# A change to a kernel

A Trainium2 kernel in raw Bass. Each change is traced through the code before it is run; then its result is given, and at the end why.

## The inputs

From the reference program:

~~~python
kernel_name = 'mk_adj_ffn_d2_adj_r2_eb9c73'
~~~

The reference program's inputs, by name, type and shape:

~~~text
x: float32 [4096, 128]
adj: float32 [4096, 4096]
L0_gnn_W: float32 [128, 128]
L0_gnn_b: float32 [128]
L0_ffn_W_in: float32 [128, 644]
L0_ffn_conv_w: float32 [384, 4]
L0_ffn_conv_b: float32 [384]
L0_ffn_dt_bias: float32 [4]
L0_ffn_A_log: float32 [4]
L0_ffn_D: float32 [4]
L0_ffn_norm_w: float32 [256]
L0_ffn_W_out: float32 [256, 128]
L0_ffn_W_lin: float32 [128, 128]
L0_ffn_b_lin: float32 [128]
L1_gnn_x2: float32 [4096, 128]
L1_gnn_eps1: float32 [1]
L1_gnn_eps2: float32 [1]
L1_gnn_W1: float32 [3, 128, 128]
L1_gnn_b1: float32 [3, 128]
L1_gnn_W2: float32 [3, 128, 128]
L1_gnn_b2: float32 [3, 128]
L1_gnn_Wm: float32 [128, 256]
L1_gnn_bm: float32 [128]
L1_ffn_Wr: float32 [128, 8]
L1_ffn_br: float32 [8]
L1_ffn_W1: float32 [8, 128, 128]
L1_ffn_b1: float32 [8, 128]
L1_ffn_g1: float32 [8, 128]
L1_ffn_be1: float32 [8, 128]
L1_ffn_m1: float32 [8, 128]
L1_ffn_v1: float32 [8, 128]
L1_ffn_W2: float32 [8, 128, 128]
L1_ffn_b2: float32 [8, 128]
L1_ffn_g2: float32 [8, 128]
L1_ffn_be2: float32 [8, 128]
L1_ffn_m2: float32 [8, 128]
L1_ffn_v2: float32 [8, 128]
L1_ffn_Wo: float32 [8, 128, 128]
L1_ffn_bo: float32 [8, 128]
~~~

## The kernel

This version passes the check below. Parts that the changes do not touch are left out, as marked.

~~~python
from contextlib import ExitStack
import concourse.bass as bass
from concourse import mybir
ALU = mybir.AluOpType
ACT = mybir.ActivationFunctionType
AX_X = mybir.AxisListType.X
F32 = mybir.dt.float32
F16 = mybir.dt.float16
BF16 = mybir.dt.bfloat16
T = 4096
D = 128
P = 128
NT = T // P
BT = 512
NB = T // BT
C = BT // P
GJ = 2
G = NT // GJ
SLOTS = 8
NBUF = 4
DI, DS, NH, HD = 256, 64, 4, 64
TAPS = 4
E = 8
LN_EPS, RMS_EPS, BN_EPS = 1e-5, 1e-5, 1e-3
KINDS = ["FQ" * 8, "FVFQFQFQFQFVFVFV", "VVQVVVQVQVQVVVQV"]
CHUNK_FILL = (1, 0, 1, 1, 1, 1, 0)
EXPERT_FILL = (1, 1, 0, 1, 0, 0, 1, 1, 1, 0)
SUMS = G // 2
EARLY = G - 2
LEAD = 4
SPLITS = [sum(k != "F" for k in kinds) for kinds in KINDS]
assert all(n % NBUF == 0 for n in SPLITS) and all(k[-1] != "F" for k in KINDS)
_WIDTHS = [
    ("ident", P), ("barred", P), ("last", P), ("ones", P),
    ("g0_b", D), ("bm", D), ("b_lin", D), ("br", E),
    ("conv_w", 3 * TAPS), ("conv_b", 3), ("skip", 2), ("norm_w", 2), ("eps1", 1), ("eps2", 1),
    ("mlp1_b", 3), ("mlp2_b", 3),
    ("g1", E), ("be1", E), ("m1", E), ("v1", E), ("b1", E),
    ("g2", E), ("be2", E), ("m2", E), ("v2", E), ("b2", E),
    ("a_log", 1), ("dt_bias", 1), ("pick", NH), ("bo", D),
    ("g0_w", D), ("w_in", 2 * DI + 2 * DS + NH), ("w_out_t", DI), ("w_lin", D),
    ("mlp1_w", 3 * D), ("mlp2_w", 3 * D), ("wm", 2 * D), ("wr", E),
    ("ew1", E * D), ("ew2", E * D), ("ewo", E * D),
]
COL, _at = {}, 0
for _name, _w in _WIDTHS:
    COL[_name] = (_at, _at + _w)
    _at += _w
PARAMS = _at
def ts(i, n):
    return bass.ts(i, n)
def wait(eng, sem, value):
    if isinstance(value, int) and value <= 0:
        return
    eng.wait_ge(sem, value)
def build(nc, x_in, x2_in, adj_in, par_in, out):
    with ExitStack() as ctx:
        def sb(name, shape):
            return ctx.enter_context(nc.sbuf_tensor(name, shape, F32))
        def sbt(name, shape, dtype):
            return ctx.enter_context(nc.sbuf_tensor(name, shape, dtype))
        def bank(name):
            return ctx.enter_context(nc.psum_tensor(name, [P, BT], F32))
        def sem(name):
            return ctx.enter_context(nc.semaphore(name))
# ... lines 66 to 102 left out
        dt_row = wide[0:NH, 6]
        da_row = sb("da_row", [NH, BT])
        mid = sbt("mid", [NH, BT], BF16)
        rows = sbt("rows", [P, BT], BF16)
        pick = sbt("pick", [P, NH, P], BF16)
        unpick = sbt("unpick", [P, NH, P], BF16)
        ident16 = sbt("ident16", [P, P], BF16)
        barred = sbt("barred", [P, P], BF16)
        acum = work[0:NH, 6]
        cols = sb("cols", [P, 2, C, NH])
        dec = sb("dec", [P, 3, C * NH])
        dece = sb("dece", [P, 3, C * NH])
        decay = [sb(f"decay{i}", [P, NH, P]) for i in range(2)]
        xt = [sb(f"xt{i}", [P, DI + DS]) for i in range(2)]
        xdt = [sb(f"xdt{i}", [P, DI]) for i in range(2)]
        xdd = [sb(f"xdd{i}", [P, DI]) for i in range(2)]
        y = [sb(f"y{i}", [P, DI]) for i in range(2)]
        y2 = [sb(f"y2{i}", [P, DI]) for i in range(2)]
        y_t = [sb(f"y_t{i}", [P, DI]) for i in range(2)]
        ssq = sb("ssq", [P, C])
        msq = sb("msq", [P, C])
        rms = sb("rms", [P, C])
        state = sb("state", [DS, DI])
        lg = sb("lg", [P, 3, C, E])
# ... lines 127 to 130 left out
        h2 = [wide[:, 5 + i] for i in range(2)]
        def pc(name, lo=0, hi=None, rows=P):
            a, b = COL[name]
            return par[0:rows, a + lo:(a + hi if hi is not None else b)]
        def as_halves(t):
            return t[:].bitcast(F16).rearrange("p t (k d) -> p t k d", k=2)
# ... lines 137 to 145 left out
        par_loaded = sem("par_loaded")
        experts_loaded = sem("experts_loaded")
        ew1_split = sem("ew1_split")
        x_loaded = sem("x_loaded")
        x_rest_loaded = sem("x_rest_loaded")
        x2_loaded = sem("x2_loaded")
        x2_split = sem("x2_split")
        rows_set = sem("rows_set")
        adj_loaded = [sem(f"adj_loaded{q}") for q in range(SLOTS)]
        adj_used = sem("adj_used")
        split_used = sem("split_used")
        hi_done = sem("hi_done")
        lo_done = {"V": sem("lo_done_v"), "Q": sem("lo_done_q")}
        adj_summed = sem("adj_summed")
        out_stored = sem("out_stored")
        consts_set = sem("consts_set")
        prep_pe = sem("prep_pe")
        prep_dve = sem("prep_dve")
        prep_act = sem("prep_act")
        prep_pool = sem("prep_pool")
        ln_stats, ln_aggr, ln_var, ln_rstd, ln_norm = (sem(n) for n in ("ln_stats", "ln_aggr", "ln_var", "ln_rstd", "ln_norm"))
        names0 = "xt_ps deg_ps sup_ps mlp_ps mg_ps z_sb xt_sb h part colsum sup deg mg dis s32 shi slo sx sf".split()
        p0 = {n: sem("p0_" + n) for n in names0}
        names1 = ("z_sb zt_ps x1 xt_ps xt_sb proj_ps zp_ps xbc dtact dtexp dtln dtrow scan zs conv carry act cols_ps cols "
                  "end_ps dec dece xT_ps xT rb_ps ee gt_ps m rest mid rows xdt xdd y_ps y0 y y2 ssq rv rms yT_ps yT o_ps "
                  "x2 x1b st_ps stmul st fhi flo").split()
        p1 = {n: sem("p1_" + n) for n in names1}
        names2 = ("z_sb mlp_ps h mg_ps xm x3 xt_ps xt_sb xt_hi xt_lo gl_ps lg mx sub ex sum rcp gate gt_ps gt_sb gb_ps gb "
                  "w1_ps h1 w2_ps h2 wo_ps acc").split()
        p2 = {n: sem("p2_" + n) for n in names2}
        holds = []
        def hold(engine):
            at = len(holds)
            holds.append(at)
            o = spare[:, at:at + 1]
            if engine is nc.gpsimd:
                engine.tensor_tensor(o, neg_half[:, 0:1], neg_half[:, 1:2], ALU.add)
            else:
                engine.tensor_copy(o, neg_half[:, 0:1])
        def counted(ph, b, q, kinds):
            before = sum(NB * sum(k in kinds for k in KINDS[i]) for i in range(ph))
            return before + b * sum(k in kinds for k in KINDS[ph]) + sum(k in kinds for k in KINDS[ph][:q + 1])
        def strip_loaded(ph, b, q):
            return 16 * ((ph * NB + b) * (G // SLOTS) + q // SLOTS + 1)
        def wait_strip_freed(eng, ph, b, q):
            kind = KINDS[ph][q]
            if kind == "F":
                wait(eng, adj_used, counted(ph, b, q, "F"))
            else:
                wait(eng, lo_done[kind], counted(ph, b, q, kind))
            if ph == 0:
                wait(eng, adj_summed, G // 2 * b + q // 2 + 1)
        def block_done(ph, b):
            return counted(ph, b, G - 1, "VQ")
        def buffer(ph, q):
            return (counted(ph, 0, q, "VQ") - 1) % NBUF
        def make_hi(act, ph, b, lo, hi):
            for q in range(lo, hi):
                if KINDS[ph][q] == "F":
                    continue
                wait(act, adj_loaded[q % SLOTS], strip_loaded(ph, b, q))
                wait(act, split_used, counted(ph, b, q, "VQ") - NBUF)
                nc.scalar.activation(halves[:, buffer(ph, q), 0], ring[:, q % SLOTS], ACT.Copy).then_inc(hi_done, 1)
        def make_lo(eng, kind, ph, b, lo, hi):
            for q in range(lo, hi):
                if KINDS[ph][q] != kind:
                    continue
                wait(eng, adj_loaded[q % SLOTS], strip_loaded(ph, b, q))
                wait(eng, hi_done, counted(ph, b, q, "VQ"))
                eng.tensor_tensor(halves[:, buffer(ph, q), 1], ring[:, q % SLOTS], halves[:, buffer(ph, q), 0],
                                  ALU.subtract).then_inc(lo_done[kind], 1)
        block = ctx.enter_context(nc.Block())
        @block.sync
        def _(sp):
            featv = feat[:].rearrange("p (s e j) d -> p s e j d", e=2, j=GJ)
            stagev = x2_stage
            def load(ph, b):
                for q in range(G):
# ... lines 224 to 229 left out
                    sp.dma_start(ring[:, q % SLOTS], adj_in[b, q]).then_inc(adj_loaded[q % SLOTS], 16)
                    if ph == 0 and isinstance(b, int) and q == 0:
                        for j in range(GJ):
                            sp.dma_start(featv[:, :, 0, j], x2_in[0, j]).then_inc(x2_loaded, 16)
# ... lines 234 to 239 left out
        def _(pe):
            def mm(o, l, r, start=True, stop=True, **k):
                return nc.tensor.matmul(o, l, r, start=start, stop=stop, **k)
# ... lines 243 to 262 left out
            def transposes(src, dst, n, done):
                for c in range(n):
                    ins = nc.tensor.transpose(dst[:, c * P:(c + 1) * P], src(c), ident)
                ins.then_inc(done, 1)
            def iter0(b, here, before):
# ... lines 268 to 273 left out
                if here:
                    adjacency(0, b, 0, 1, feat, feat16, p0["z_sb"])
                    if isinstance(b, int) and b == 0:
                        pe.wait_ge(x2_split, 4)
                    adjacency(0, b, 1, 4, feat, feat16, None)
                    if isinstance(b, int) and b == 0:
                        pe.wait_ge(par_loaded, 16)
                    wait(pe, ln_norm, 4 * (b + 1))
                    transposes(lambda c: xhat[:, c, :], tr_ps, C, p0["xt_ps"])
                for l in range(3):
# ... lines 284 to 290 left out
                    if here:
                        adjacency(0, b, 4 * l + 4, 4 * l + (8 if l < 2 else 6), feat, feat16, None)
                    if here and l == 0:
                        wait(pe, p0["xt_sb"], b + 1)
                        wait(pe, p0["sup"], b)
# ... lines 296 to 309 left out
                ins = mm(b6[:, k * P:(k + 1) * P], pc("w_out_t", k * P, (k + 1) * P), pc("w_lin"))
            ins.then_inc(prep_pe, 1)
            iter0(1, True, True)
            with pe.Fori(2, NB) as b:
                iter0(b, True, True)
            iter0(NB, False, True)
            pe.wait_ge(p0["sf"], NB)
            pe.wait_ge(p0["slo"], NB)
            pe.wait_ge(p0["mg"], NB)
            pe.wait_ge(rows_set, 5)
            pe.wait_ge(prep_dve, 7)
            pe.wait_ge(prep_pool, 8)
            def chunk_scores(a, c):
                n = C * a + c
                wait(pe, p1["act"], 4 * a + 4)
                wait(pe, p1["xT"], n)
                if c == 0:
                    wait(pe, p1["xbc"], 3 * a + 3)
                cc = slice(c * P, (c + 1) * P)
                for k in range(2):
                    nc.tensor.transpose(b4[:, k * P:(k + 1) * P], xs[k][:, cc], ident)
                nc.tensor.transpose(b4[:, DI:DI + DS], bs[:, cc], pc("ident", 0, DS, rows=DS)).then_inc(p1["xT_ps"], 1)
                wait(pe, p1["ee"], n)
                wait(pe, p1["dec"], 3 * a + 3)
                wait(pe, p1["rows"], 3 * a + 3)
                mm(b5[:].rearrange("p (h l) -> p h l", h=NH), ident16[:], barred[:].unsqueeze(1).broadcast_to([P, NH, P]),
                   skip_group_check=True)
                for h in range(NH):
                    mm(b5[:, h * P:(h + 1) * P], pick[:, h, :], rows[:, cc], start=False, stop=False, skip_group_check=True)
                    ins = mm(b5[:, h * P:(h + 1) * P], rows[:, cc], unpick[:, h, :], start=False, stop=(h == NH - 1),
                             skip_group_check=True)
                ins.then_inc(p1["rb_ps"], 1)
                wait(pe, p1["m"], n)
                mm(b2[:, 0:P], bs[:, cc], cs[:, cc]).then_inc(p1["gt_ps"], 1)
            def chunk_outputs(a, c):
                n = C * a + c
                i = c % 2
                cc = slice(c * P, (c + 1) * P)
                wait(pe, p1["xdd"], n + 1)
                wait(pe, p1["st"], n)
                mm(b3[0:DS, 0:DI], xt[i][:, DI:DI + DS], xdd[i][:]).then_inc(p1["st_ps"], 1)
                wait(pe, p1["y"], n)
                wait(pe, p1["zs"], 2 * a + 2)
                mm(b6[:, DI:2 * DI], cs[:, cc], state[:], skip_group_check=True)
                for k in range(2):
                    mm(b6[:, k * P:(k + 1) * P], xs[k][:, cc], skip_d[:, k, :], start=False, stop=False,
                       skip_group_check=True)
                wait(pe, p1["m"], n + 1)
                wait(pe, p1["xdt"], n + 1)
                for h in range(NH):
                    ins = mm(b6[:, h * HD:(h + 1) * HD], decay[i][:, h, :], xdt[i][:, h * HD:(h + 1) * HD],
                             start=False, stop=(h == NH - 1), skip_group_check=True)
                ins.then_inc(p1["y_ps"], 1)
            def chunk_turn(a, c):
                n = C * a + c
                wait(pe, p1["y2"], n + 1)
                wait(pe, p1["yT"], n)
                for k in range(2):
                    ins = nc.tensor.transpose(b7[:, k * P:(k + 1) * P], y2[c % 2][:, k * P:(k + 1) * P], ident)
                ins.then_inc(p1["yT_ps"], 1)
            def chunk_project(a, c):
                n = C * a + c
                wait(pe, p1["yT"], n + 1)
                wait(pe, p1["x2"], n)
                for k in range(2):
                    ins = mm(tr_ps[:, 0:D], y_t[c % 2][:, k * P:(k + 1) * P], w_ol[:, k, :], start=(k == 0), stop=(k == 1))
                ins.then_inc(p1["o_ps"], 1)
            def iter1(b, here, before):
                a = b - 1
                seam = isinstance(b, int) and b == NB
                def fill(lo, hi):
                    if here:
                        adjacency(1, b, lo, hi, sup, sup16, p1["z_sb"])
                    elif seam:
                        for q in range(lo, min(hi, EARLY)):
                            pe.wait_ge(p1["flo"], q // 2 + 1)
                            adjacency(2, 0, q, q + 1, feat, feat16, None)
                if before:
                    wait(pe, p1["z_sb"], b)
                    wait(pe, p1["yT"], C * a)
                    transposes(lambda c: z_t[:, c * P:(c + 1) * P], b7, C, p1["zt_ps"])
                fill(0, 5)
# ... lines 392 to 396 left out
                if before:
                    wait(pe, p1["xt_sb"], b)
                    wait(pe, p1["ee"], C * a)
                    mm(b5[0:NH, :], pc("w_in", 2 * DI + 2 * DS, 2 * DI + 2 * DS + NH), xhat_t[:]).then_inc(p1["proj_ps"], 1)
                    wait(pe, p1["m"], C * a)
                    wait(pe, p1["st"], C * a)
                    wait(pe, p1["xT"], C * a)
                    for k, bk in enumerate((b2, b3, b4)):
                        mm(bk[:], pc("w_in", DI + k * P, DI + (k + 1) * P), xhat_t[:]).then_inc(p1["proj_ps"], 1)
# ... lines 406 to 413 left out
                if before:
                    wait(pe, p1["scan"], C * b)
                    wait(pe, p1["dtact"], 2 * b)
                    mm(b5[:, BT - 1:BT], ident, pc("ones", 0, 1))
# ... lines 418 to 423 left out
                if before:
                    wait(pe, p1["cols"], b)
                    mm(b5[:, 0:C * NH], pc("last"), cols[:, 0, :, :].rearrange("p c h -> p (c h)")).then_inc(p1["end_ps"], 1)
                fill(10, 11)
                at = 11
# ... lines 429 to 449 left out
            def expert_in(a, e):
                n = E * a + e
                wait(pe, p2["h1"], n - 1 if e else n)
                bk = (b4, b5)[e % 2]
                if e == 0:
                    wait(pe, p2["xt_lo"], a + 1)
                mm(bk[:], ew1_16[:, e, 0], xt16[:, 0], start=True, stop=False)
                mm(bk[:], ew1_16[:, e, 1], xt16[:, 0], start=False, stop=False)
                mm(bk[:], ew1_16[:, e, 0], xt16[:, 1], start=False, stop=True).then_inc(p2["w1_ps"], 1)
            def expert_mid(a, e):
                n = E * a + e
                wait(pe, p2["h1"], n + 1)
                wait(pe, p2["h2"], n)
                mm(b6[:], pc("ew2", e * D, (e + 1) * D), h1[e % 2][:]).then_inc(p2["w2_ps"], 1)
            def expert_out(a, e):
                n = E * a + e
                wait(pe, p2["h2"], n + 1)
                wait(pe, p2["acc"], C * n)
                for c in range(C):
                    ins = mm(b7[:, c * D:(c + 1) * D], h2[e % 2][:, c * P:(c + 1) * P], pc("ewo", e * D, (e + 1) * D))
                ins.then_inc(p2["wo_ps"], 1)
            def iter2(b, here, before):
                a = b - 1
                at = 0
                def fill(n):
                    nonlocal at
                    if here:
                        adjacency(2, b, at, at + n, feat, feat16, p2["z_sb"])
                        at += n
                fill(1)
                if before:
# ... lines 481 to 500 left out
                    for e in range(E + 2):
# ... lines 502 to 505 left out
                        if e == 2:
                            wait(pe, p2["gate"], b)
                            for c in range(C):
                                ins = nc.tensor.transpose(b3[0:E, c * P:(c + 1) * P], gate[:, c, :], ident)
                            ins.then_inc(p2["gt_ps"], 1)
                        if e == 3:
                            wait(pe, p2["gt_sb"], b)
# ... lines 513 to 528 left out
        def _(act):
            A = nc.scalar.activation
# ... lines 531 to 538 left out
            act.wait_ge(par_loaded, 16)
            A(a_neg[:, 0:1], pc("a_log", rows=NH), ACT.Exp).then_inc(prep_act, 1)
            def iter0(b, here, before, upcoming):
                if before:
# ... lines 543 to 547 left out
                if here:
                    make_hi(act, 0, b, LEAD, 6)
                    wait(act, p0["xt_ps"], b + 1)
                    wait(act, p0["sup_ps"], b)
                    A(xhat_t[:], tr_ps[:], ACT.Copy).then_inc(p0["xt_sb"], 1)
                    make_hi(act, 0, b, 6, 8)
                for l in range(3):
                    if before:
# ... lines 556 to 558 left out
                        A(hid[l][:], b2[:], ACT.Relu, bias=pc("mlp2_b", l, l + 1)).then_inc(p0["h"], 1)
                    if here and l < 2:
                        make_hi(act, 0, b, 4 * l + 4 + LEAD, 4 * l + 8 + LEAD)
                if before:
# ... lines 563 to 566 left out
                    for c in range(C):
                        A(fresh[:, c, :], sup[:, 4 * a + c, :], ACT.Copy, scale=dis[:, ts(4 * a + c, 1)]).then_inc(p0["s32"], 1)
                    wait(act, p0["s32"], 4 * a + 4)
                    A(sup[:, ts(2 * a, GJ), :], fresh[:, 0:GJ, :], ACT.Copy).then_inc(p0["sf"], 1)
                    A(sup16[:, ts(2 * a + 1, GJ), 0, :], fresh[:, GJ:, :], ACT.Copy).then_inc(p0["shi"], 1)
                if upcoming:
                    make_hi(act, *upcoming, 0, LEAD)
# ... lines 574 to 580 left out
            def next_halves(a):
                wait(act, ln_norm, 4 * (NB + 2 * a + 2))
                A(feat16[:, ts(a, C), 0, :], fresh[:], ACT.Copy).then_inc(p1["fhi"], 1)
            def iter1(b, here, upcoming):
                a = b - 1
                def hi(lo, hi):
                    make_hi(act, *here, lo, hi)
                wait(act, split_used, block_done(1, a))
                wait(act, p1["zt_ps"], a)
                if isinstance(b, int) and b == 1:
                    wait(act, p0["mlp_ps"], 3 * NB)
                A(z_t[:], acc_ps[:], ACT.Copy).then_inc(p1["z_sb"], 1)
                hi(LEAD, 6)
                if not isinstance(b, int) or b > 1:
                    next_halves(a - 1)
                hi(6, 8)
                wait(act, p1["xt_ps"], b)
                wait(act, p1["zp_ps"], 2 * a)
                if isinstance(b, int) and b == 1:
                    wait(act, p0["sup_ps"], NB)
                A(xhat_t[:], tr_ps[:], ACT.Copy).then_inc(p1["xt_sb"], 1)
                dtb = pc("dt_bias", rows=NH)
                wait(act, p1["proj_ps"], 4 * a + 1)
                wait(act, p1["cols_ps"], a)
                A(dt_row[:], b5[0:NH, :], ACT.Relu, bias=dtb).then_inc(p1["dtact"], 1)
                A(da_row[:], b5[0:NH, :], ACT.Abs, bias=dtb).then_inc(p1["dtact"], 1)
                for k, bk in enumerate((b2, b3, b4)):
                    wait(act, p1["proj_ps"], 4 * a + k + 2)
                    wait(act, p1["carry"], 3 * (a + 1))
                    A(xbc[k][:, TAPS - 1:], bk[:], ACT.Copy).then_inc(p1["xbc"], 1)
                hi(8, 10)
                wait(act, p1["dtact"], 2 * b)
                A(da_row[:], da_row[:], ACT.Exp, scale=-1.0).then_inc(p1["dtexp"], 1)
                wait(act, p1["dtexp"], b)
                A(da_row[:], da_row[:], ACT.Ln, bias=1.0).then_inc(p1["dtln"], 1)
                for k, bk in enumerate((b6, b7)):
                    wait(act, p1["zp_ps"], 2 * a + k + 1)
                    wait(act, p1["y2"], C * a)
                    A(zs[:, 2 * k:2 * k + 2, :].rearrange("p c d -> p (c d)"), bk[:], ACT.Silu).then_inc(p1["zs"], 1)
                hi(10, 12)
                wait(act, p1["y_ps"], C * a)
                wait(act, p1["st_ps"], C * a)
                for k in range(2):
                    wait(act, p1["conv"], 12 * a + 9 + k + 1)
                    A(xs[k][:], conv[k][:, 1, :], ACT.Silu, bias=pc("conv_b", k, k + 1)).then_inc(p1["act"], 1)
                wait(act, p1["conv"], 12 * a + 12)
                cb = pc("conv_b", 2, 3)
                A(bs[:], conv[2][0:DS, 1, :], ACT.Silu, bias=cb[0:DS, :]).then_inc(p1["act"], 1)
                A(cs[:], conv[2][DS:2 * DS, 1, :], ACT.Silu, bias=cb[DS:2 * DS, :]).then_inc(p1["act"], 1)
                wait(act, p1["mid"], b)
                A(rows[32:32 + NH, :], mid[:], ACT.Copy).then_inc(p1["rows"], 1)
                hi(12, at[0] + 2)
                wait(act, p1["dec"], 3 * b)
                A(dece[:], dec[:], ACT.Exp).then_inc(p1["dece"], 1)
                for step in range(C + 2):
                    if step < C:
                        c, n, i = step, C * a + step, step % 2
                        wait(act, p1["xT_ps"], n + 1)
                        wait(act, p1["st_ps"], n - 1)
                        A(xt[i][:], b4[:, 0:DI + DS], ACT.Copy).then_inc(p1["xT"], 1)
                        wait(act, p1["rb_ps"], n + 1)
                        wait(act, p1["y_ps"], n - 1)
                        if c == 0:
                            wait(act, p1["flo"], a)
                            wait(act, p1["fhi"], a)
                        A(decay[i][:].rearrange("p h l -> p (h l)"), b5[:], ACT.Exp).then_inc(p1["ee"], 1)
                    if step >= 2:
                        c, n, i = step - 2, C * a + step - 2, step % 2
                        wait(act, p1["y2"], n + 1)
                        wait(act, p1["ssq"], n)
                        wait(act, p1["o_ps"], n - 1)
                        A(y_t[i][:], y2[i][:], ACT.Square, accum_out=ssq[:, c:c + 1]).then_inc(p1["ssq"], 1)
                        wait(act, p1["yT_ps"], n + 1)
                        wait(act, p1["ssq"], n + 1)
                        A(y_t[i][:], b7[:, 0:DI], ACT.Copy).then_inc(p1["yT"], 1)
                    hi(min(at[step] + 2, G), min(at[step + 1] + 2, G))
                    if step == C:
# ... lines 658 to 669 left out
            def iter2(b, here, upcoming):
                a = b - 1
                def hi(lo, hi):
                    if here:
                        make_hi(act, 2, b, lo, hi)
# ... lines 675 to 686 left out
                wait(act, p2["w1_ps"], E * a)
                A(xhat_t[:], tr_ps[:], ACT.Copy).then_inc(p2["xt_sb"], 1)
                A(xt16[:, 0], tr_ps[:], ACT.Copy).then_inc(p2["xt_hi"], 1)
                hi(9, 11)
                wait(act, p2["sub"], b)
                A(lg[:, 2], lg[:, 1], ACT.Exp).then_inc(p2["ex"], 1)
                for e in range(E + 1):
# ... lines 694 to 699 left out
                    if e >= 1:
# ... lines 701 to 703 left out
                        A(h2[(e - 1) % 2][:], b6[:], ACT.Relu, scale=bn_s[:, E + e - 1:E + e], bias=bn_f[:, E + e - 1:E + e]).then_inc(p2["h2"], 1)
                    if upcoming and e == E - 1:
                        make_hi(act, *upcoming, 0, 2)
            act.wait_ge(prep_pool, 8)
# ... lines 708 to 713 left out
        def _(dve):
            V = nc.vector
            def norm_stats(n, tile):
                norm_sums(n, tile)
                norm_aggregate(n)
            def norm_sums(n, tile):
                wait(dve, ln_aggr, 4 * n)
                hold(V)
                for c in range(C):
                    V.bn_stats(stats[:, c, :], tile(c)).then_inc(ln_stats, 1)
            def norm_aggregate(n):
                wait(dve, ln_norm, 4 * n)
                wait(dve, ln_stats, 4 * n + 4)
                hold(V)
                for c in range(C):
                    V.bn_aggr(mv[:, c, :], stats[:, c, :]).then_inc(ln_aggr, 1)
            def norm_apply(n, tile, dst):
                wait(dve, ln_rstd, n + 1)
                for c in range(C):
                    V.tensor_scalar(dst(c), tile(c), mv[:, c, 0:1], rstd[:, c:c + 1], ALU.subtract, ALU.mult).then_inc(ln_norm, 1)
            V.memset(neg_half[:], -0.5).then_inc(consts_set, 1)
            V.memset(state[:], 0.0).then_inc(consts_set, 1)
# ... lines 736 to 741 left out
            for j in range(GJ):
                V.tensor_tensor(odd[:, :, j, 1], x2_stage[:, :, j], odd[:, :, j, 0], ALU.subtract).then_inc(x2_split, 1)
            dve.wait_ge(x_loaded, 16)
            norm_stats(0, lambda c: x[:, c, :])
# ... lines 746 to 749 left out
            def prepare():
# ... lines 751 to 755 left out
                for k in range(2):
                    V.tensor_scalar(w_ol[:, k, :], b6[:, k * P:(k + 1) * P], pc("norm_w", k, k + 1), None, ALU.mult).then_inc(prep_dve, 1)
                V.memset(rows[:], 0.0).then_inc(rows_set, 1)
                V.tensor_copy(pick[:], pc("pick").unsqueeze(2).broadcast_to([P, NH, P])).then_inc(rows_set, 1)
                V.tensor_scalar(unpick[:], pc("pick").unsqueeze(2).broadcast_to([P, NH, P]), -1.0, None, ALU.mult).then_inc(rows_set, 1)
                V.tensor_copy(ident16[:], ident).then_inc(rows_set, 1)
                V.tensor_copy(barred[:], pc("barred")).then_inc(rows_set, 1)
            def rows4(ap):
                return ap[:].rearrange("p (c d) -> p c d", c=C)
            def bias4(name):
                return pc(name).unsqueeze(1).broadcast_to([P, C, D])
            def iter0(b, here, before, follows):
# ... lines 768 to 771 left out
                if here:
                    for k in range(G // 2):
# ... lines 774 to 779 left out
                        if k:
                            wait(dve, adj_summed, G // 2 * b + k + 1)
                            wait(dve, p0["colsum"], SUMS * b + k - 1)
                            V.tensor_tensor(pair, pair, part[k % 2], ALU.add).then_inc(p0["colsum"], 1)
                        if k == 1 and follows:
                            if isinstance(b, int) and b == 0:
                                dve.wait_ge(x_rest_loaded, 16)
                            norm_stats(b + 1, lambda c: x[:, 4 * (b + 1) + c, :])
                        if k == 4:
                            wait(dve, p0["sup_ps"], b + 1)
                            V.tensor_tensor(sup[:, ts(b, C), :], rows4(b3), bias4("g0_b"), ALU.add).then_inc(p0["sup"], 1)
                        if k == 6 and follows:
                            wait(dve, p0["xt_ps"], b + 1)
                            norm_apply(b + 1, lambda c: x[:, 4 * (b + 1) + c, :], lambda c: xhat[:, c, :])
# ... lines 794 to 796 left out
                if before:
# ... lines 798 to 801 left out
                    odd = ts(2 * a + 1, GJ)
                    V.tensor_tensor(sup16[:, odd, 1, :], fresh[:, GJ:, :], sup16[:, odd, 0, :], ALU.subtract).then_inc(p0["slo"], 1)
            iter0(0, True, False, True)
            prepare()
# ... lines 806 to 808 left out
            dve.wait_ge(ew1_split, 1)
            V.tensor_tensor(ew1_16[:, :, 1], ew1_stage, ew1_16[:, :, 0], ALU.subtract).then_inc(ew1_split, 1)
            with dve.Fori(2, NB - 1) as b:
                iter0(b, True, True, True)
# ... lines 813 to 816 left out
            def next_halves(a):
                wait(dve, ln_norm, 4 * (NB + 2 * a + 2))
                wait(dve, p1["fhi"], a + 1)
                V.tensor_tensor(feat16[:, ts(a, C), 1, :], fresh[:], feat16[:, ts(a, C), 0, :], ALU.subtract).then_inc(p1["flo"], 1)
            def iter1(b, here, upcoming):
                a = b - 1
                t0 = 4 * a
                def lo(q0, q1):
                    make_lo(dve, "V", *here, q0, q1)
# ... lines 826 to 829 left out
                wait(dve, p1["zt_ps"], a + 1)
                if isinstance(a, int) and a == 0:
                    dve.wait_ge(p0["sx"], 2 * NB)
                for c in range(C):
                    V.scalar_tensor_tensor(out=x[:, t0 + c, :], in0=b7[:, c * P:(c + 1) * P], scalar=dis[:, ts(t0 + c, 1)],
                                           in1=x[:, t0 + c, :], op0=ALU.mult, op1=ALU.add).then_inc(p1["x1"], 1)
                wait(dve, p1["x1"], 4 * a + 4)
                n = NB + 2 * a
                norm_sums(n, lambda c: x[:, t0 + c, :])
                if late:
                    norm_apply(n - 1, lambda c: x[:, t0 - C + c, :], lambda c: fresh[:, c, :])
                norm_aggregate(n)
                lo(2, 5)
                norm_apply(n, lambda c: x[:, t0 + c, :], lambda c: xhat[:, c, :])
                if late:
                    next_halves(a - 1)
                lo(5, 6)
                for j in range(TAPS):
                    for k in range(3):
                        wait(dve, p1["xbc"], 3 * a + k + 1)
                        w = pc("conv_w", k * TAPS + j, k * TAPS + j + 1)
                        src = xbc[k][:, j:j + BT]
                        if j == 0:
                            wait(dve, p1["conv"], 12 * a)
                            wait(dve, p1["act"], 4 * a)
                            V.tensor_scalar(conv[k][:, 0, :], src, w, None, ALU.mult).then_inc(p1["conv"], 1)
                        else:
                            wait(dve, p1["conv"], 12 * a + 3 * (j - 1) + k + 1)
                            V.scalar_tensor_tensor(out=conv[k][:, j % 2, :], in0=src, scalar=w, in1=conv[k][:, (j - 1) % 2, :],
                                                   op0=ALU.mult, op1=ALU.add).then_inc(p1["conv"], 1)
                    if j == 1:
                        wait(dve, p1["dtln"], a + 1)
                        wait(dve, p1["cols_ps"], a)
                        V.tensor_tensor(dt_row[:], dt_row[:], da_row[:], ALU.add).then_inc(p1["dtrow"], 1)
                        wait(dve, p1["dtrow"], 2 * a + 1)
                        V.tensor_scalar(da_row[:], dt_row[:], a_neg[:, 1:2], None, ALU.mult).then_inc(p1["dtrow"], 1)
                        wait(dve, p1["dtrow"], 2 * a + 2)
                        for c in range(C):
                            cc = slice(c * P, (c + 1) * P)
                            V.tensor_tensor_scan(acum[:, cc], pc("ones", rows=NH), da_row[:, cc], 0.0, ALU.mult, ALU.add).then_inc(p1["scan"], 1)
                    if j == 2:
                        lo(6, 9)
                        wait(dve, p1["cols_ps"], a + 1)
                        wait(dve, p1["xdt"], C * a)
                        V.tensor_copy(cols[:].rearrange("p k c h -> p (k c h)"), b5[:, 0:2 * C * NH]).then_inc(p1["cols"], 1)
                wait(dve, p1["conv"], 12 * a + 12)
                for k in range(3):
                    V.tensor_copy(xbc[k][:, 0:TAPS - 1], xbc[k][:, BT:BT + TAPS - 1]).then_inc(p1["carry"], 1)
                wait(dve, p1["scan"], C * a + C)
                wait(dve, p1["rb_ps"], C * a)
                V.tensor_copy(rows[0:NH, :], acum).then_inc(p1["rows"], 1)
                wait(dve, p1["rows"], 3 * a + 1)
                V.tensor_tensor(da_row[:], acum, rows[0:NH, :], ALU.subtract).then_inc(p1["rest"], 1)
                wait(dve, p1["rest"], a + 1)
                V.tensor_copy(mid[:], da_row[:]).then_inc(p1["mid"], 1)
                wait(dve, p1["mid"], a + 1)
                V.tensor_tensor(rows[64:64 + NH, :], da_row[:], mid[:], ALU.subtract).then_inc(p1["rows"], 1)
                lo(9, 10)
                wait(dve, p1["end_ps"], a + 1)
                wait(dve, p1["cols"], a + 1)
                wait(dve, p1["dece"], a)
                ac = cols[:, 0].rearrange("p c h -> p (c h)")
                V.tensor_tensor(dec[:, 0, :], b5[:, 0:C * NH], ac, ALU.subtract).then_inc(p1["dec"], 1)
                V.tensor_copy(dec[:, 1, :], ac).then_inc(p1["dec"], 1)
                V.tensor_copy(dec[:, 2, :], b5[:, 0:C * NH]).then_inc(p1["dec"], 1)
                lo(10, 12)
                def heads(ap, n):
                    return ap.unsqueeze(2).broadcast_to([ap.shape[0], NH, n])
                for step in range(C + 3):
                    if 1 <= step <= C:
                        c, n, i = step - 1, C * a + step - 1, (step - 1) % 2
                        wait(dve, p1["y_ps"], n + 1)
                        wait(dve, p1["dece"], a + 1)
                        wait(dve, p1["y2"], n - 1)
                        V.tensor_tensor(y[i][:].rearrange("p (h d) -> p h d", h=NH), b6[:, DI:2 * DI].rearrange("p (h d) -> p h d", h=NH),
                                        heads(dece[:, 1, c * NH:(c + 1) * NH], HD), ALU.mult).then_inc(p1["y0"], 1)
                        wait(dve, p1["st"], n)
                        st = state[:].rearrange("p (h d) -> p h d", h=NH)
                        V.tensor_tensor(st, st, heads(dece[0:DS, 2, c * NH:(c + 1) * NH], HD), ALU.mult).then_inc(p1["stmul"], 1)
                        wait(dve, p1["y0"], n + 1)
                        V.tensor_tensor(y[i][:], b6[:, 0:DI], y[i][:], ALU.add).then_inc(p1["y"], 1)
                        wait(dve, p1["stmul"], n + 1)
                        wait(dve, p1["st_ps"], n + 1)
                        V.tensor_tensor(state[:], state[:], b3[0:DS, 0:DI], ALU.add).then_inc(p1["st"], 1)
                    if step < C:
                        c, n, i = step, C * a + step, step % 2
                        wait(dve, p1["ee"], n + 1)
                        wait(dve, p1["gt_ps"], n + 1)
                        V.tensor_tensor(decay[i][:], decay[i][:], b2[:, 0:P].unsqueeze(1).broadcast_to([P, NH, P]), ALU.mult).then_inc(p1["m"], 1)
                    if step == C + 2:
                        make_lo(dve, "V", *upcoming, 0, 2)
                    if step >= 3:
                        c, n = step - 3, C * a + step - 3
                        wait(dve, p1["o_ps"], n + 1)
                        wait(dve, p1["rms"], n + 1)
                        wait(dve, p1["x1b"], a + 1)
                        V.scalar_tensor_tensor(out=x[:, t0 + c, :], in0=tr_ps[:, 0:D], scalar=rms[:, c:c + 1], in1=x[:, t0 + c, :],
                                               op0=ALU.mult, op1=ALU.add).then_inc(p1["x2"], 1)
                    if step == 1:
# ... lines 929 to 943 left out
            def iter2(b, here, upcoming):
                a = b - 1
                t0 = 4 * a
                def lo(q0, q1):
                    if here:
                        make_lo(dve, "V", 2, b, q0, q1)
# ... lines 950 to 960 left out
                wait(dve, p2["xt_hi"], b)
                V.tensor_tensor(xt16[:, 1], xhat_t[:], xt16[:, 0], ALU.subtract).then_inc(p2["xt_lo"], 1)
                lo(8, 10)
                wait(dve, p2["gl_ps"], b)
                wait(dve, p2["gt_ps"], a)
                V.tensor_tensor(lg[:, 0], b3[:, 0:C * E].rearrange("p (c e) -> p c e", c=C),
                                pc("br").unsqueeze(1).broadcast_to([P, C, E]), ALU.add).then_inc(p2["lg"], 1)
                wait(dve, p2["lg"], b)
                V.tensor_reduce(red[:, 0, :], lg[:, 0], AX_X, ALU.max).then_inc(p2["mx"], 1)
                wait(dve, p2["mx"], b)
                V.tensor_tensor(lg[:, 1], lg[:, 0], red[:, 0, :].unsqueeze(2).broadcast_to([P, C, E]), ALU.subtract).then_inc(p2["sub"], 1)
                wait(dve, p2["ex"], b)
                V.tensor_reduce(red[:, 1, :], lg[:, 2], AX_X, ALU.add).then_inc(p2["sum"], 1)
# ... lines 974 to 980 left out
                for e in range(E):
# ... lines 982 to 992 left out
                    if e == 0:
                        wait(dve, p2["gt_ps"], b)
                        V.tensor_copy(gate_t[:], b3[0:E, :]).then_inc(p2["gt_sb"], 1)
                    if e == 1:
# ... lines 997 to 1005 left out
        def _(pool):
            Q = nc.gpsimd
            def norm_rstd(n):
                wait(pool, ln_aggr, 4 * n + 4)
                wait(pool, ln_rstd, n)
                hold(Q)
                Q.tensor_scalar(var[:], mv[:, :, 1], LN_EPS, None, ALU.add).then_inc(ln_var, 1)
                wait(pool, ln_var, n + 1)
                Q.tensor_tensor(rstd[:], var[:], neg_half[:, 0:C], ALU.pow).then_inc(ln_rstd, 1)
            pool.wait_ge(consts_set, 1)
            norm_rstd(0)
            def batch_norm():
                pool.wait_ge(par_loaded, 16)
                for k, (v, g, m, bb, be) in enumerate((("v1", "g1", "m1", "b1", "be1"), ("v2", "g2", "m2", "b2", "be2"))):
# ... lines 1020 to 1023 left out
                    Q.tensor_tensor(bn_t[:, 1, s], bn_t[:, 0, s], neg_half[:, s], ALU.pow).then_inc(prep_pool, 1)
                    Q.tensor_tensor(bn_t[:, 2, s], pc(bb), pc(m), ALU.subtract).then_inc(prep_pool, 1)
                    pool.wait_ge(prep_pool, base + 3)
                    Q.tensor_tensor(bn_s[:, s], pc(g), bn_t[:, 1, s], ALU.mult).then_inc(prep_pool, 1)
# ... lines 1028 to 1033 left out
            def degrees(a):
                wait(pool, p0["deg"], a + 1)
                d = p0["dis"]
                hold(Q)
                Q.tensor_scalar(dg[:, 0, :], deg[:], 0.0, None, ALU.is_equal).then_inc(d, 1)
                wait(pool, d, 5 * a + 1)
                Q.tensor_tensor(dg[:, 1, :], deg[:], dg[:, 0, :], ALU.add).then_inc(d, 1)
                Q.tensor_scalar(dg[:, 3, :], dg[:, 0, :], -1.0, 1.0, ALU.mult, ALU.add).then_inc(d, 1)
                wait(pool, d, 5 * a + 3)
                Q.tensor_tensor(dg[:, 2, :], dg[:, 1, :], neg_half[:, 0:C], ALU.pow).then_inc(d, 1)
                wait(pool, d, 5 * a + 4)
                Q.tensor_tensor(dis[:, ts(a, C)], dg[:, 2, :], dg[:, 3, :], ALU.mult).then_inc(d, 1)
            def own_share(a):
                tb = ts(a, C)
                wait(pool, p0["s32"], 4 * a + 4)
                wait(pool, p0["sx"], 2 * a)
                hold(Q)
                Q.tensor_tensor(decay[1][:], fresh[:], dis[:, tb].unsqueeze(2).broadcast_to([P, C, D]), ALU.mult).then_inc(p0["sx"], 1)
                wait(pool, p0["sx"], 2 * a + 1)
                hold(Q)
                Q.tensor_tensor(x[:, tb, :], x[:, tb, :], decay[1][:], ALU.add).then_inc(p0["sx"], 1)
            def iter0(b, before, upcoming, norm):
                if before:
                    degrees(b - 1)
                make_lo(pool, "Q", 0, b, LEAD, 8)
                if norm:
                    norm_rstd(b + 1)
                make_lo(pool, "Q", 0, b, 8, G)
                if before:
                    own_share(b - 1)
                if upcoming:
                    make_lo(pool, "Q", *upcoming, 0, LEAD)
            make_lo(pool, "Q", 0, 0, 0, LEAD)
            iter0(0, False, (0, 1), True)
            batch_norm()
            iter0(1, True, (0, 2), True)
            with pool.Fori(2, NB - 1) as b:
                iter0(b, True, (0, b + 1), True)
            iter0(NB - 1, True, None, False)
            degrees(NB - 1)
            own_share(NB - 1)
            def iter1(b, here, upcoming):
                a = b - 1
                if not isinstance(b, int) or b > 1:
                    norm_rstd(NB + 2 * a - 1)
                norm_rstd(NB + 2 * a)
                make_lo(pool, "Q", *here, LEAD, 8)
                tb = ts(a, C)
                wait(pool, ln_norm, 4 * (NB + 2 * a + 1))
                hold(Q)
                Q.tensor_tensor(x[:, tb, :], x[:, tb, :], pc("b_lin").unsqueeze(1).broadcast_to([P, C, D]), ALU.add).then_inc(p1["x1b"], 1)
                make_lo(pool, "Q", *here, 8, 12)
                for step in range(C + 2):
                    if step < C:
                        c, n, i = step, C * a + step, step % 2
                        wait(pool, p1["xT"], n + 1)
                        wait(pool, p1["cols"], a + 1)
                        wait(pool, p1["y_ps"], n - 1)
                        h3 = lambda ap: ap.rearrange("p (h d) -> p h d", h=NH)
                        Q.tensor_tensor(h3(xdt[i][:]), h3(xt[i][:, 0:DI]), cols[:, 1, c, :].unsqueeze(2).broadcast_to([P, NH, HD]),
                                        ALU.mult).then_inc(p1["xdt"], 1)
                        wait(pool, p1["xdt"], n + 1)
                        wait(pool, p1["dece"], a + 1)
                        wait(pool, p1["st_ps"], n - 1)
                        Q.tensor_tensor(h3(xdd[i][:]), h3(xdt[i][:]), dece[:, 0, c * NH:(c + 1) * NH].unsqueeze(2).broadcast_to([P, NH, HD]),
                                        ALU.mult).then_inc(p1["xdd"], 1)
                    if 1 <= step <= C:
                        c, n, i = step - 1, C * a + step - 1, (step - 1) % 2
                        wait(pool, p1["y"], n + 1)
                        wait(pool, p1["zs"], 2 * a + 2)
                        wait(pool, p1["yT_ps"], n - 1)
                        wait(pool, p1["ssq"], n - 1)
                        Q.tensor_tensor(y2[i][:], y[i][:], zs[:, c, :], ALU.mult).then_inc(p1["y2"], 1)
                    if step >= 2:
                        c, n = step - 2, C * a + step - 2
                        wait(pool, p1["ssq"], n + 1)
                        wait(pool, p1["rms"], n)
                        hold(Q)
                        Q.tensor_scalar(msq[:, c:c + 1], ssq[:, c:c + 1], 1.0 / DI, RMS_EPS, ALU.mult, ALU.add).then_inc(p1["rv"], 1)
                        wait(pool, p1["rv"], n + 1)
                        wait(pool, p1["x2"], C * a)
                        Q.tensor_tensor(rms[:, c:c + 1], msq[:, c:c + 1], neg_half[:, 0:1], ALU.pow).then_inc(p1["rms"], 1)
                if upcoming:
                    make_lo(pool, "Q", *upcoming, 0, LEAD)
# ... lines 1118 to 1129 left out
                def lo(q0, q1):
                    if here:
                        make_lo(pool, "Q", 2, b, q0, q1)
# ... lines 1133 to 1150 left out
def kernel(**inputs):
# ... lines 1152 to 1156 left out
    par = np.zeros((P, PARAMS), np.float32)
    def put(name, a, rows=P):
        lo, hi = COL[name]
        par[0:rows, lo:hi] = a
# ... lines 1161 to 1200 left out
    args = [nc.dram_tensor(n, a.shape, mybir.dt.from_np(a.dtype), kind="ExternalInput").ap() for n, a in arrays.items()]
    res = nc.dram_tensor("out_dram", (NB, P, C, D), F32, kind="ExternalOutput").ap()
# ... lines 1203 to 1206 left out
~~~

## The check

Each version is built for the chip and then run in the instruction-level simulator with its race detector on. The run must end, and the outputs must be finite and agree with the reference within bounds. A version can fail by a data race, a semaphore race, a deadlock, NaN or inf, wrong values, a read of memory that it has not written, or a refusal by the build. The simulator fills memory that was never written with NaN and refuses most reads of bytes that still belong to an earlier tile.

## Change 1, to the kernel above

~~~diff
--- before.py
+++ after.py
@@ -24,7 +24,7 @@
 LN_EPS, RMS_EPS, BN_EPS = 1e-5, 1e-5, 1e-3
 KINDS = ["FQ" * 8, "FVFQFQFQFQFVFVFV", "VVQVVVQVQVQVVVQV"]
 CHUNK_FILL = (1, 0, 1, 1, 1, 1, 0)
-EXPERT_FILL = (1, 1, 0, 1, 0, 0, 1, 1, 1, 0)
+EXPERT_FILL = (0, 1, 1, 0, 1, 0, 1, 1, 1, 0)
 SUMS = G // 2
 EARLY = G - 2
 LEAD = 4
@@ -167,7 +167,7 @@
         names0 = "xt_ps deg_ps sup_ps mlp_ps mg_ps z_sb xt_sb h part colsum sup deg mg dis s32 shi slo sx sf".split()
         p0 = {n: sem("p0_" + n) for n in names0}
         names1 = ("z_sb zt_ps x1 xt_ps xt_sb proj_ps zp_ps xbc dtact dtexp dtln dtrow scan zs conv carry act cols_ps cols "
-                  "end_ps dec dece xT_ps xT rb_ps ee gt_ps m rest mid rows xdt xdd y_ps y0 y y2 ssq rv rms yT_ps yT o_ps "
+                  "end_ps dec dece xT_ps xT rb_ps ee gt_ps m coarse rest mid rows xdt xdd y_ps y0 y y2 ssq rv rms yT_ps yT o_ps "
                   "x2 x1b st_ps stmul st fhi flo").split()
         p1 = {n: sem("p1_" + n) for n in names1}
         names2 = ("z_sb mlp_ps h mg_ps xm x3 xt_ps xt_sb xt_hi xt_lo gl_ps lg mx sub ex sum rcp gate gt_ps gt_sb gb_ps gb "
@@ -331,7 +331,7 @@
                 nc.tensor.transpose(b4[:, DI:DI + DS], bs[:, cc], pc("ident", 0, DS, rows=DS)).then_inc(p1["xT_ps"], 1)
                 wait(pe, p1["ee"], n)
                 wait(pe, p1["dec"], 3 * a + 3)
-                wait(pe, p1["rows"], 3 * a + 3)
+                wait(pe, p1["rows"], 2 * a + 2)
                 mm(b5[:].rearrange("p (h l) -> p h l", h=NH), ident16[:], barred[:].unsqueeze(1).broadcast_to([P, NH, P]),
                    skip_group_check=True)
                 for h in range(NH):
@@ -617,18 +617,20 @@
                     wait(act, p1["zp_ps"], 2 * a + k + 1)
                     wait(act, p1["y2"], C * a)
                     A(zs[:, 2 * k:2 * k + 2, :].rearrange("p c d -> p (c d)"), bk[:], ACT.Silu).then_inc(p1["zs"], 1)
+                wait(act, p1["scan"], C * b)
+                A(rows[0:NH, :], acum, ACT.Copy).then_inc(p1["coarse"], 1)
                 hi(10, 12)
                 wait(act, p1["y_ps"], C * a)
                 wait(act, p1["st_ps"], C * a)
                 for k in range(2):
                     wait(act, p1["conv"], 12 * a + 9 + k + 1)
                     A(xs[k][:], conv[k][:, 1, :], ACT.Silu, bias=pc("conv_b", k, k + 1)).then_inc(p1["act"], 1)
+                wait(act, p1["mid"], b)
+                A(rows[32:32 + NH, :], mid[:], ACT.Copy).then_inc(p1["rows"], 1)
                 wait(act, p1["conv"], 12 * a + 12)
                 cb = pc("conv_b", 2, 3)
                 A(bs[:], conv[2][0:DS, 1, :], ACT.Silu, bias=cb[0:DS, :]).then_inc(p1["act"], 1)
                 A(cs[:], conv[2][DS:2 * DS, 1, :], ACT.Silu, bias=cb[DS:2 * DS, :]).then_inc(p1["act"], 1)
-                wait(act, p1["mid"], b)
-                A(rows[32:32 + NH, :], mid[:], ACT.Copy).then_inc(p1["rows"], 1)
                 hi(12, at[0] + 2)
                 wait(act, p1["dec"], 3 * b)
                 A(dece[:], dec[:], ACT.Exp).then_inc(p1["dece"], 1)
@@ -854,6 +856,13 @@
                             wait(dve, p1["act"], 4 * a)
                             V.tensor_scalar(conv[k][:, 0, :], src, w, None, ALU.mult).then_inc(p1["conv"], 1)
                         else:
+                            if j == 3 and k == 1:
+                                wait(dve, p1["coarse"], a + 1)
+                                wait(dve, p1["rb_ps"], C * a)
+                                V.tensor_tensor(da_row[:], acum, rows[0:NH, :], ALU.subtract).then_inc(p1["rest"], 1)
+                            if j == 3 and k == 2:
+                                wait(dve, p1["rest"], a + 1)
+                                V.tensor_copy(mid[:], da_row[:]).then_inc(p1["mid"], 1)
                             wait(dve, p1["conv"], 12 * a + 3 * (j - 1) + k + 1)
                             V.scalar_tensor_tensor(out=conv[k][:, j % 2, :], in0=src, scalar=w, in1=conv[k][:, (j - 1) % 2, :],
                                                    op0=ALU.mult, op1=ALU.add).then_inc(p1["conv"], 1)
@@ -875,14 +884,7 @@
                 wait(dve, p1["conv"], 12 * a + 12)
                 for k in range(3):
                     V.tensor_copy(xbc[k][:, 0:TAPS - 1], xbc[k][:, BT:BT + TAPS - 1]).then_inc(p1["carry"], 1)
-                wait(dve, p1["scan"], C * a + C)
-                wait(dve, p1["rb_ps"], C * a)
-                V.tensor_copy(rows[0:NH, :], acum).then_inc(p1["rows"], 1)
-                wait(dve, p1["rows"], 3 * a + 1)
-                V.tensor_tensor(da_row[:], acum, rows[0:NH, :], ALU.subtract).then_inc(p1["rest"], 1)
-                wait(dve, p1["rest"], a + 1)
-                V.tensor_copy(mid[:], da_row[:]).then_inc(p1["mid"], 1)
-                wait(dve, p1["mid"], a + 1)
+                wait(dve, p1["mid"], b)
                 V.tensor_tensor(rows[64:64 + NH, :], da_row[:], mid[:], ALU.subtract).then_inc(p1["rows"], 1)
                 lo(9, 10)
                 wait(dve, p1["end_ps"], a + 1)
~~~

### Trace

1. The diff, in order.
   - `EXPERT_FILL` goes from (1,1,0,1,0,0,1,1,1,0) to (0,1,1,0,1,0,1,1,1,0). It sets how many phase 2 strips PE takes per expert step.
   - A new semaphore `coarse` joins `names1`.
   - PE's wait on `rows` becomes `2 * a + 2`.
   - ACT gains `A(rows[0:NH, :], acum, ACT.Copy)` behind `scan`, counted on `coarse`. Its copy of `mid` into `rows[32:32 + NH]` moves ahead of `bs` and `cs`.
   - In the DVE tap loop, `rest` moves to j = 3, k = 1 and `mid` to j = 3, k = 2.
   - After the taps, DVE's own copy into `rows[0:NH]` goes, together with the waits on `scan`, `rb_ps`, `rows` (3a+1) and `rest`. The last subtract waits on `mid` at b.

2. `EXPERT_FILL` sums: 1+1+1+1+1+1 = 6 before and 0+1+1+0+1+0+1+1+1+0 = 6 after, over ten steps. The strip total stays G = 16, with ten strips taken ahead of the expert steps. Running sums were 1,2,2,3,3,3,4,5,6,6 and are now 0,1,2,2,3,3,4,5,6,6. Strip 10 moves from step 0 to step 1, strip 11 from 1 to 2, and strip 12 from 3 to 4.

3. Can a later strip starve a producer? Only `make_hi` waits on `split_used`, at `counted(...) - NBUF`, so strip q needs strips through q-4. `KINDS[2]` has no "F". Strips 14 and 15 need 10 and 11, now taken at steps 1 and 2. The next block's `make_hi(act, *upcoming, 0, 2)` at e = 7 needs 12 and 13, taken at steps 4 and 6, and `expert_mid` at those steps needs no `h1` past e = 7. ACT asking for strip 14 before `h1` of expert 0 would be one way to stall. The printed code has ACT at `hi(9, 11)` just before that loop. Where strips 11 to 15 are made is in left-out lines of `iter2`, and nothing is guessed about them. Taking strips later only relaxes what PE itself waits for.

4. Semaphore space: the printed names come to 33 general, 19, 50 and 28, so 130, and 131 with `coarse`. The Trainium skill's overview gives 256 per core.

5. The new ACT copy: does it read a finished `acum`? The four `tensor_tensor_scan` calls per block each increment `scan`. ACT waits for `C * b`: 4 at b = 1, 16 at b = 4, 32 at b = 8. That is every scan of block a = b-1, so the read is ordered. Later blocks overwrite `acum` only after DVE has passed `wait(dve, p1["coarse"], a + 1)`, so the reverse hazard is covered too.

6. The ACT copy writes `rows[0:NH]` without a wait on `rb_ps`. Could PE still be reading the previous block's rows? In block a-1 ACT itself waited `rb_ps` at n+1 for step 3: C(a-1)+3+1 = C·a. At a = 1 that is 4, so all four chunk groups are complete. DVE's `rest` read of these bytes in the previous block finished before `mid`, and ACT waited `mid` there. In the first block the `memset(rows)` counts on `rows_set`. PE waits `rows_set` at 5 before phase 1, and the copy depends on phase 1's projections. Nothing unordered remains at this write.

7. `rest`, at j = 3, k = 1, waits `coarse` a+1, which implies the scans through ACT's wait. That replaces the deleted `scan` wait for both the `acum` read and the overwrite of `da_row`, which the scans read. At j = 2 DVE has already waited `cols_ps` a+1. ACT's Ln write of `da_row` was covered at j = 1 by `dtln`.

8. `mid` at k = 2 waits `rest` a+1. Its previous contents were read by ACT's copy to `rows[32:]` and DVE's subtract into `rows[64:]`. Both are counted on `rows`, PE's `rb_ps` follows the `rows` wait, and `rest` waited `rb_ps` at C·a. Overwriting is therefore ordered. The subtract into `rows[64:64 + NH]` inherits that same `rb_ps` wait, and `mid` at b = a+1 covers its two inputs.

9. Does the count 2a+2 match the producers? Each block now has one ACT increment (32:36) and one DVE increment (64:68): 2, 4, ..., 16 over eight blocks. For an early pass, one engine would have to increment for block a+1 before the other did for block a. ACT's next increment needs the next `mid`, issued after `rest` waited `rb_ps` through PE's full wait. DVE's next one has the same guard. PE also reads rows 0 to 3, written under `coarse`; DVE waited `coarse` before its `rows` increment, so the chain reaches PE.

10. `da_row` in the next block: ACT's Abs write follows ACT's own wait on the last `rb_ps`, which follows PE's `rows` wait, hence DVE's final read.

11. Is there a cycle in ACT → DVE → ACT? ACT's wait on `scan` needs DVE through j = 1. That depends on `xbc`, `dtln` and earlier `hi` work, all issued before it. DVE's wait on `coarse` at j = 3 needs ACT past `zs`, which needs the `zp_ps` matmuls and the previous block's `y2`. PE's strips by then need halves below 10: `hi(8, 10)` precedes, `lo(6, 9)` runs at j = 2, and strip 9 of phase 1 is kind Q on Pool. ACT's `mid` wait then sits after `conv` 12a+11, and DVE reaches `mid` before conv 12 without needing `bs` or `cs`. `hi(10, 12)` comes after `coarse`, so DVE is not held by it. The loop stays open.

12. Values and operands: ACT's Copy reads fp32 SBUF at partition 0 and writes bf16 SBUF at partition 0. The Trainium skill's ScalarE page describes fp32 compute with either dtype. Whatever the rounding, `rest` subtracts the stored coarse value, so the three-part split still sums to `acum`. `rest`'s two SBUF inputs both start at partition 0, in one quadrant.

13. Weighing: no fault follows from the printed lines. The riskiest new access is ACT's write to `rows[0:NH]`, closed by its own `wait(act, p1["rb_ps"], n + 1)` in the previous block and by `wait(act, p1["scan"], C * b)`. The remaining doubt is a stall from the `EXPERT_FILL` shift against unseen `hi` calls. The forecast is that the version passes.

Verdict before the run: it passes the check (chance of passing: 88 in 100).

### Result

The version passed the check.

## Why change 1 passed

A near version failed with a data race:

~~~text
RaceCondition: Serialization hazard (Pool instruction with Q7 core 4 writing SBUF partitions 64-79 then Pool instruction with Q7 core 0 writing SBUF partitions 64-79): the earlier instruction is Pool instruction #198 and engine Pool is only synchronized with Pool instructions through #195 when the current instruction issues; two Q7 cores both reading, or both writing, the same 16 SBUF partitions at the same time can corrupt data and hang the Pool engine (seen on trn2 hardware). Make the Pool engine wait for the earlier instruction's completion before it issues the current one.
Earlier instruction:
[cut]
~~~

From that version to this one:

~~~diff
--- before.py
+++ after.py
@@ -885,4 +885,6 @@
                 for k in range(3):
                     V.tensor_copy(xbc[k][:, 0:TAPS - 1], xbc[k][:, BT:BT + TAPS - 1]).then_inc(p1["carry"], 1)
+                wait(dve, p1["mid"], b)
+                V.tensor_tensor(rows[64:64 + NH, :], da_row[:], mid[:], ALU.subtract).then_inc(p1["rows"], 1)
                 lo(9, 10)
                 wait(dve, p1["end_ps"], a + 1)
@@ -1084,6 +1086,4 @@
                 Q.tensor_tensor(x[:, tb, :], x[:, tb, :], pc("b_lin").unsqueeze(1).broadcast_to([P, C, D]), ALU.add).then_inc(p1["x1b"], 1)
                 make_lo(pool, "Q", *here, 8, 12)
-                wait(pool, p1["mid"], b)
-                Q.tensor_tensor(rows[64:64 + NH, :], da_row[:], mid[:], ALU.subtract).then_inc(p1["rows"], 1)
                 for step in range(C + 2):
                     if step < C:
~~~

The easiest place to break is the last of the three `rows` writes, `rows[64:64 + NH, :]`. In this version DVE issues it behind `wait(dve, p1["mid"], b)`. That wait orders `mid` and, through `rest`, `da_row`; `rest` in turn waited `rb_ps` at `C * a`, so PE has finished with the old rows. `rows` gains two counts per block, matching `2 * a + 2`.

The near version issued the same subtract from Pool, after `make_lo(pool, "Q", *here, 8, 12)`, also behind a wait on `mid`. Its data dependency was met; the failure is between Pool's own cores. An output that starts at partition 64 puts core 0 on partitions 64-79, while core 4 covers them in an operand that starts at 0. The message reports exactly that: core 4 then core 0 writing 64-79, with Pool synchronized only through #195 and the earlier instruction #198. The pair's source lines are cut; the earlier one is likely strip 9's `lo` subtract, the only "Q" strip in 8 to 11.

The rule comes from the message. The Trainium skill's GPSIMD page supports half of it: consecutive Pool instructions are no barrier between Q7 cores. With the subtract on DVE, that pair does not exist.

The trace in hindsight. The forecast was right. Steps 8 and 9 decided it: DVE's subtract into `rows[64:64 + NH]` is ordered by `mid` and the earlier `rb_ps` wait, and the count 2a+2 has one ACT and one DVE producer per block. One sentence is false: step 3 says that only `make_hi` waits on `split_used`, but ACT's `iter1` also has `wait(act, split_used, block_done(1, a))`. That wait is for phase 1 strips, so it leaves step 3's account of the phase 2 strips as it was. The recounts hold: 130 semaphores, then 131; `EXPERT_FILL` 6 and 6; `scan` 4, 16, 32; `rows` up to 16.

The trace never names the hazard the near version met, since no Pool line changes here. Step 3 rested on left-out `iter2` lines, and step 11 on left-out fills and `zp_ps` matmuls. The pass settles the stall doubt from `EXPERT_FILL` in the simulator; the chip was not run.

To carry over. When a small operation on a partition slice that does not start at 0 is moved to Pool, count the Q7 cores from the operand's start and check that Pool waits for the completion of its preceding instructions in which other cores read the partitions that it reads, or write the partitions that it writes; a wait on the data's producer need not do that.
